# A change to a kernel

A Trainium2 kernel in raw Bass. Each change is traced through the code before it is run; then its result is given, and at the end why.

## The inputs

The reference program's inputs, by name, type and shape:

~~~text
x: float32 [12500, 128]
src: int32 [212500]
dst: int32 [212500]
edge_attr_50: float32 [212500, 50]
edge_weight: float32 [212500]
L0_gnn_mlp_w1: float32 [50, 128]
L0_gnn_mlp_b1: float32 [128]
L0_gnn_mlp_w2: float32 [128, 128]
L0_gnn_mlp_b2: float32 [128]
L0_gnn_lin1_w: float32 [128, 128]
L0_gnn_lin2_w: float32 [128, 128]
L0_gnn_lin2_b: float32 [128]
L0_gnn_lin_w: float32 [128, 128]
L0_gnn_lin_b: float32 [128]
~~~

## The kernel

This version passes the check below.

~~~python
import numpy as np
import concourse.bass as bass
from concourse import mybir
from contextlib import ExitStack
NODES = 12500
EDGES = 212500
D = 128
NG = 50
TILE = 128
NT = -(-EDGES // TILE)
QT = 4
QE = QT * TILE
NQ = -(-NT // QT)
WIN = 64
WIDE = 512
NWIDE = -(-NODES // WIDE)
CHQ = 4
ODD = 64
NCH = -(-NQ // CHQ)
LN2 = float(np.log(2.0))
CLAMP = 40.0
EPS = 1e-5
MAGIC = 12582912.0
NNC = -(-NODES // 512)
FULL = (NODES // 512) * 512
PER = FULL // TILE
NR = 16
NPC = NNC + NR
NPT = NPC * QT
def done_by(c):
    return NQ - 1 if c == NNC - 1 else min(NQ - 1, -(-(c + 1) * 512 * EDGES // (NODES * QE)) + (4 if c < NNC - 5 else 2 if c < NNC - 2 else 0))
def starts(c):
    return done_by(c) + 6
STEPS = NQ + 10
FLAG_STEP = 18
Y_POOL = 3
NFL = -(-NT // 512)
AT_STEP = {starts(c): c for c in range(NNC)}
def quad(q):
    t0 = q * QT
    n = min(QT, NT - t0)
    last = min(TILE, EDGES - (t0 + n - 1) * TILE)
    return t0, n, last
def gnn_kernel(nc, x, src_t, dst_t, dbase, ew_t, attr_t, w1, b1, w2, b2, lin1, lin2, lin2b, lin, linb, eye, win, due,
               one, zero, out):
    f32, bf16, i32 = mybir.dt.float32, mybir.dt.bfloat16, mybir.dt.int32
    ALU = mybir.AluOpType
    ACT = mybir.ActivationFunctionType
    XG_N, TB_N, X1_N, OH_N = 26, 4, 4, 3
    ST_N, XR_N = 6, 4
    AT_N = 3
    xp = nc.dram_tensor("xp_scratch", (NODES, D), f32, kind="Internal").ap()
    ctx = ExitStack()
    with ctx:
        def sb(name, shape, dt=f32):
            return ctx.enter_context(nc.sbuf_tensor(name, shape, dt))
        def ps(name):
            return ctx.enter_context(nc.psum_tensor(name, [128, 512], f32))
        def sem(name):
            return ctx.enter_context(nc.semaphore(name))
        AG = sb("AG", [128, NWIDE * WIDE])
        XR = [sb(f"XR{i}", [128, 512]) for i in range(XR_N)]
        IX = sb("IX", [128, NT], i32)
        DI = sb("DI", [128, NT], i32)
        REL = sb("REL", [128, NT])
        CC = sb("CC", [128, NT])
        CK = sb("CK", [128, NT])
        BI = sb("BI", [128, NQ], i32)
        BF = sb("BF", [128, NQ])
        FM = sb("FM", [1, 2])
        TF = sb("TF", [128, 512])
        DUE = TF[0:1, 0:NQ]
        W1 = sb("W1", [ODD + NG + 1, D])
        W2 = sb("W2", [D, D])
        L1 = sb("L1", [D, D])
        L2 = sb("L2", [D, D])
        L3 = sb("L3", [D, D])
        EYE = sb("EYE", [D, D])
        WI = sb("WI", [128, WIDE])
        B3 = sb("B3", [128, 2])
        ones = sb("ones", [128, 128], bf16)
        SCR = sb("SCR", [128, max(-(-NT // 2), NPT * 6)])
        ST = SCR[:, 0:NPT * 6].rearrange("p (t s) -> p t s", s=6)
        VB = SCR[:, 0:-(-NT // 2)].bitcast(bf16)[:, 0:NT]
        FT = sb("FT", [1, NT], i32)
        FL = sb("FL", [1, 1], i32)
        IX1 = sb("IX1", [128, 1], i32)
        D1 = sb("D1", [128, 2])
        C1 = sb("C1", [128, 1])
        BPB = sb("BPB", [128, 2, 512], bf16)
        BP = [BPB[:, i, :] for i in range(2)]
        BR = sb("BR", [128, 2, 2, D])
        AT = [sb(f"AT{i}", [ODD + NG + 1, CHQ // 2 * QE]) for i in range(AT_N)]
        TB = [sb(f"TB{i}", [128, 512]) for i in range(TB_N)]
        XG = [sb(f"XG{i}", [128, 512]) for i in range(XG_N)]
        OH = [sb(f"OH{i}", [128, QT, WIN]) for i in range(OH_N)]
        HALF = sb("HALF", [128, 1])
        MV = sb("MV", [128, NPT, 2])
        RV = sb("RV", [128, NPT])
        RS = sb("RS", [128, NPT])
        RT = sb("RT", [128, NPT])
        PX = [ps(f"PX{i}") for i in range(X1_N)]
        PW = [ps(f"PW{i}") for i in range(2)]
        PA = ps("PA")
        PF = ps("PF")
        PN = PW + [PA, PX[3]]
        ZT = [sb(f"ZT{i}", [128, 512]) for i in range(3)]
        STG = [XG[NR + i] for i in range(ST_N)]
        s_wt = sem("s_wt")
        s_tb = sem("s_tb")
        s_bs = sem("s_bs")
        s_b3 = sem("s_b3")
        s_i0 = sem("s_i0")
        s_ix = sem("s_ix")
        s_dx = sem("s_dx")
        s_xn = [sem(f"s_xn{i}") for i in range(14)]
        s_v = sem("s_v")
        s_bp = sem("s_bp")
        s_cw = sem("s_cw")
        s_cst = sem("s_cst")
        s_sin = sem("s_sin")
        s_mv = sem("s_mv")
        s_sub = sem("s_sub")
        s_ms = sem("s_ms")
        s_nw = sem("s_nw")
        s_st = sem("s_st")
        s_mn = sem("s_mn")
        s_rl = sem("s_rl")
        s_rs = sem("s_rs")
        s_ce = sem("s_ce")
        s_re = sem("s_re")
        s_pp = sem("s_pp")
        s_xe = sem("s_xe")
        s_xs = [sem(f"s_xs{i}") for i in range(ST_N)]
        s_at = [sem(f"s_at{i}") for i in range(AT_N)]
        s_x1 = sem("s_x1")
        s_ex = sem("s_ex")
        s_ln = sem("s_ln")
        s_h = sem("s_h")
        s_w = sem("s_w")
        s_oh = sem("s_oh")
        s_g = [sem(f"s_g{i}") for i in range(XG_N)]
        s_m = sem("s_m")
        s_ab = sem("s_ab")
        s_sc = sem("s_sc")
        s_ac = sem("s_ac")
        s_f1 = sem("s_f1")
        s_fc = sem("s_fc")
        s_fx = sem("s_fx")
        s_fl = sem("s_fl")
        s_fh = sem("s_fh")
        s_f2 = sem("s_f2")
        s_fo = sem("s_fo")
        s_vb = sem("s_vb")
        s_fp = sem("s_fp")
        s_ft = sem("s_ft")
        s_za = sem("s_za")
        s_zb = sem("s_zb")
        s_zg = sem("s_zg")
        s_out = [sem(f"s_out{i}") for i in range(XR_N)]
        s_xr = [sem(f"s_xr{i}") for i in range(XR_N)]
        s_az = sem("s_az")
        s_bq = sem("s_bq")
        def nodes(c):
            n0 = c * 512
            w = min(512, NODES - n0)
            return n0, w, [(o, min(TILE, w - o)) for o in range(0, w, TILE)]
        def sums(q):
            return PX[NQ % X1_N] if q == NQ - 1 else PA
        def parts(c):
            if c < NNC:
                return nodes(c)[2]
            return [(o, TILE) for o in range(0, QE, TILE)]
        def source(c):
            return AG[:, c * 512:(c + 1) * 512] if c < NNC else XG[c - NNC][:, :]
        XL = [0, 1] + list(range(2, NNC, 2)) + [NNC]
        BATCHES = [0, 2, 6, 10, 14, 18, 22, NNC] + list(range(NNC + 4, NPC, 4)) + [NPC]
        def batch(b):
            return BATCHES[b], BATCHES[b + 1], 4 * BATCHES[b], 4 * BATCHES[b + 1]
        def batch_of(c):
            return max(b for b in range(len(BATCHES) - 1) if BATCHES[b] <= c)
        X3 = x[0:FULL, :].rearrange("(p t) d -> p t d", p=TILE)
        P3 = xp[0:FULL, :].rearrange("(p t) d -> p t d", p=TILE)
        half = [OH[i][:, :, :].rearrange("p k w -> p (k w)").bitcast(bf16).rearrange("p (k i d) -> p k i d", k=2, i=2)
                for i in range(2)]
        B16 = [half[0][:, 0], half[0][:, 1], half[1][:, 0]]
        first = ExitStack()
        block = first.enter_context(nc.Block())
        @block.sync
        def _(e):
            e.dma_start(IX[:, 0:NR * QT], src_t[:, 0:NR * QT]).then_inc(s_i0, 16)
            for j in range(len(XL) - 1):
                c0, c1 = XL[j], min(XL[j + 1], FULL // 512)
                if c0 < c1:
                    e.dma_start(AG[:, c0 * 512:c1 * 512].rearrange("p (t d) -> p t d", d=D),
                                X3[:, c0 * QT:c1 * QT, :]).then_inc(s_xn[j], 16)
                if XL[j + 1] == NNC:
                    for o, m in parts(NNC - 1):
                        e.dma_start(AG[0:m, FULL + o:FULL + o + D], x[FULL + o:FULL + o + m, :]).then_inc(s_xn[j], 16)
                if j == 1:
                    e.dma_start(EYE[:, :], eye).then_inc(s_wt, 16)
                    e.dma_start(L1[:, :], lin1).then_inc(s_wt, 16)
            def keep(c):
                e.wait_ge(s_xe, c + 1)
                slot, done = STG[c % ST_N], s_xs[c % ST_N]
                if c < FULL // 512:
                    e.dma_start(P3[:, c * QT:(c + 1) * QT, :],
                                slot[:, :].rearrange("p (t d) -> p t d", d=D)).then_inc(done, 16)
                else:
                    for o, m in parts(c):
                        e.dma_start(xp[FULL + o:FULL + o + m, :], slot[0:m, o:o + D]).then_inc(done, 16)
            tables = [(CC[:, :], ew_t, s_tb), (IX[:, NR * QT:], src_t[:, NR * QT:], s_ix),
                      (B3[:, 0:1], lin2b.rearrange("(p a) -> p a", a=1), s_bs),
                      (BR[:, 0, 0, :], b2.partition_broadcast(128), s_bs),
                      (BR[:, 0, 1, :], linb.partition_broadcast(128), s_bs),
                      (DI[:, :], dst_t, s_dx), (BI[:, :], dbase.partition_broadcast(128), s_dx),
                      (W1[0:NG, :], w1, s_dx), (W1[NG:NG + 1, :], b1.rearrange("(a d) -> a d", a=1), s_dx),
                      (W1[ODD:ODD + NG, :], w1, s_dx),
                      (W1[ODD + NG:ODD + NG + 1, :], b1.rearrange("(a d) -> a d", a=1), s_dx), (W2[:, :], w2, s_dx), (WI[:, :], win, s_dx),
                      (DUE, due.rearrange("(a q) -> a q", a=1), s_dx), (L2[:, :], lin2, s_dx), (L3[:, :], lin, s_dx)]
            tables += [(AT[i][r + NG:r + NG + 1, :], one, s_dx) for i in range(AT_N) for r in (0, ODD)]
            for c in range(NNC):
                keep(c)
                if c >= 3 and c % 2 and tables:
                    for _ in range(3):
                        if tables:
                            to, frm, done = tables.pop(0)
                            e.dma_start(to, frm).then_inc(done, 16)
            assert not tables
            def load(k):
                if k >= AT_N:
                    e.wait_ge(s_x1, min(NQ, (k - AT_N + 1) * CHQ))
                for r in range(2):
                    A = AT[k % AT_N][ODD * r:ODD * r + NG, :]
                    if k < NCH - 1:
                        e.dma_start(A.rearrange("p (j e) -> p j e", e=QE),
                                    attr_t[:, k * CHQ * QE:(k + 1) * CHQ * QE].rearrange(
                                        "p (j r e) -> p r j e", r=2, e=QE)[:, r]).then_inc(s_at[k % AT_N], 16)
                    else:
                        for j in range(CHQ // 2):
                            e0 = (k * CHQ + 2 * j + r) * QE
                            w = min(QE, EDGES - e0)
                            e.dma_start(A[:, j * QE:j * QE + w], attr_t[:, e0:e0 + w]).then_inc(s_at[k % AT_N], 16)
            load(0)
            e.wait_ge(s_sub, NNC)
            e.dma_start(AG[:, :], zero.partition_broadcast(128)).then_inc(s_az, 16)
            for k in range(1, AT_N):
                load(k)
            def again(c):
                n0, w, tiles = nodes(c)
                if c >= XR_N:
                    e.wait_ge(s_out[c % XR_N], 16 * (c // XR_N))
                full = w // TILE
                slot, done = XR[c % XR_N], s_xr[c % XR_N]
                e.dma_start(slot[:, 0:full * D].rearrange("p (t d) -> p t d", d=D),
                            x[n0:n0 + full * TILE, :].rearrange("(t p) d -> p t d", p=TILE)).then_inc(done, 16)
                if w % TILE:
                    n1 = n0 + full * TILE
                    e.dma_start(slot[0:w % TILE, full * D:full * D + D], x[n1:n1 + w % TILE, :]).then_inc(done, 16)
            def store(c):
                n0, w, tiles = nodes(c)
                e.wait_ge(s_fo, c + 1)
                full = w // TILE
                e.dma_start(out[n0:n0 + full * TILE, :].rearrange("(t p) d -> p t d", p=TILE),
                            XR[c % XR_N][:, 0:full * D].rearrange("p (t d) -> p t d", d=D)
                            ).then_inc(s_out[c % XR_N], 16)
                if w % TILE:
                    n1 = n0 + full * TILE
                    e.dma_start(out[n1:n1 + w % TILE, :], XR[c % XR_N][0:w % TILE, full * D:full * D + D]
                                ).then_inc(s_out[c % XR_N], 16)
            c = r = 0
            for k in range(AT_N, NCH):
                load(k)
                while c < NNC and (k - AT_N) * CHQ >= starts(c) + 6:
                    store(c)
                    c += 1
                while r < min(NNC, c + XR_N) and (k - AT_N) * CHQ >= starts(r) - 12:
                    again(r)
                    r += 1
            for c in range(c, NNC):
                while r < min(NNC, c + XR_N):
                    again(r)
                    r += 1
                store(c)
            for i in range(XR_N):
                n = len(range(i, NNC, XR_N))
                e.wait_ge(s_out[i], 16 * n + (16 if (NNC - 1) % XR_N == i and NODES % TILE else 0))
        @block.gpsimd
        def _(e):
            e.wait_ge(s_i0, 16)
            for q in range(NR):
                t0, n, last = quad(q)
                for k in range(n):
                    e.indirect_dma_start(XG[q][:, k * D:(k + 1) * D], None, x,
                                         bass.IndirectOffsetOnAxis(ap=IX[:, t0 + k:t0 + k + 1], axis=0)
                                         ).then_inc(s_g[q], 16)
            e.wait_ge(s_ix, 16)
            for i in range(ST_N):
                n = len(range(i, NNC, ST_N))
                e.wait_ge(s_xs[i], 16 * n + (16 if (NNC - 1) % ST_N == i else 0))
            for q in range(NR, NQ):
                t0, n, last = quad(q)
                if q >= XG_N:
                    e.wait_ge(s_sc, q - XG_N + 1)
                for k in range(n):
                    p = last if k == n - 1 else TILE
                    e.indirect_dma_start(XG[q % XG_N][0:p, k * D:(k + 1) * D], None, xp,
                                         bass.IndirectOffsetOnAxis(ap=IX[0:p, t0 + k:t0 + k + 1], axis=0)
                                         ).then_inc(s_g[q % XG_N], 16)
        @block.scalar
        def _(e):
            def rstd(b):
                _, _, t0, t1 = batch(b)
                e.wait_ge(s_mv, b + 1)
                e.activation(RV[:, t0:t1], RV[:, t0:t1], ACT.Ln).then_inc(s_rl, 1)
                e.wait_ge(s_rl, b + 1)
                e.activation(RS[:, t0:t1], RV[:, t0:t1], ACT.Exp, scale=-0.5).then_inc(s_rs, 1)
            e.preload_act_table_set("natural_log_exp_and_others")
            def carry(c):
                e.wait_ge(s_pp, c + 1)
                e.wait_ge(s_nw, batch_of(c) + 1)
                if ST_N <= c < NNC:
                    e.wait_ge(s_xs[c % ST_N], 16 * (c // ST_N))
                to = STG[c % ST_N] if c < NNC else XG[c - NNC]
                for k, (o, m) in enumerate(parts(c)):
                    ins = e.activation(to[0:m, o:o + D], PN[c % 4][0:m, o:o + D], ACT.Copy,
                                       scale=RS[0:m, QT * c + k:QT * c + k + 1])
                ins.then_inc(s_xe, 1)
            def cutoff():
                e.wait_ge(s_b3, 1)
                for k in range(3):
                    row = slice(32 * k, 32 * k + 1)
                    e.activation(BP[0][row, :].rearrange("p (n d) -> p n d", d=D),
                                 B16[k][row, 0:1, :].to_broadcast([1, QT, D]), ACT.Copy).then_inc(s_bq, 1)
                    e.activation(BP[1][row, 0:D], B16[k][row, 1, :], ACT.Copy).then_inc(s_bq, 1)
                e.wait_ge(s_cst, 1)
                e.wait_ge(s_cw, 1)
                e.activation(CK[:, :], CK[:, :], ACT.Sin, scale=float(np.pi)).then_inc(s_sin, 1)
                e.wait_ge(s_sin, 1)
                e.activation(CK[:, :], CK[:, :], ACT.Square).then_inc(s_sin, 1)
                e.wait_ge(s_sin, 2)
                e.activation(CC[:, :], CK[:, :], ACT.Copy, scale=-1.0, bias=1.0).then_inc(s_sin, 1)
                e.preload_act_table_set("natural_log_exp_and_others")
            for c in range(NPC + 3):
                if c == NNC + 5:
                    cutoff()
                for b in range(len(BATCHES) - 1):
                    if c == BATCHES[b + 1] - 1:
                        rstd(b)
                if c < NPC:
                    w = parts(c)[-1][0] + parts(c)[-1][1]
                    e.wait_ge(s_ce, c + 1)
                    if c >= 3:
                        e.wait_ge(s_pp, c - 2)
                    e.activation(ZT[c % 3][:, 0:w], PX[c % 3][:, 0:w], ACT.Relu).then_inc(s_re, 1)
                if 0 <= c - 3 < NPC:
                    carry(c - 3)
            for i in range(STEPS):
                q = i
                if q < NQ:
                    t0, n, last = quad(q)
                    w = (n - 1) * TILE + last
                    T = TB[q % TB_N]
                    e.wait_ge(s_x1, q + 1)
                    if q >= TB_N:
                        e.wait_ge(s_w, q - TB_N + 1)
                    e.activation(T[:, 0:w], PX[q % X1_N][:, 0:w], ACT.Abs).then_inc(s_ab, 1)
                    e.wait_ge(s_ab, q + 1)
                    e.activation(T[:, 0:w], T[:, 0:w], ACT.Exp, scale=-1.0).then_inc(s_ex, 1)
                    e.wait_ge(s_ex, q + 1)
                    e.activation(T[:, 0:w], T[:, 0:w], ACT.Ln, scale=0.5, bias=HALF[:, :]).then_inc(s_ln, 1)
                if i - 1 in AT_STEP:
                    c = AT_STEP[i - 1]
                    n0, w, _ = nodes(c)
                    e.wait_ge(s_fc, c + 1)
                    e.activation(TF[:, 0:w], TF[:, 0:w], ACT.Exp).then_inc(s_fx, 1)
                    e.wait_ge(s_fx, c + 1)
                    e.activation(TF[:, 0:w], TF[:, 0:w], ACT.Ln, scale=0.5, bias=HALF[:, :]).then_inc(s_fl, 1)
        @block.vector
        def _(e):
            chain = [0]
            def link(ins):
                chain[0] += 1
                ins.then_inc(s_v, 1)
                e.wait_ge(s_v, chain[0])
            e.memset(HALF[:, :], 0.5).then_inc(s_cst, 1)
            e.memset(ones[:, :], 1.0).then_inc(s_cst, 1)
            link(e.memset(BPB[:, :, :], 0.0))
            e.memset(MV[:, QT * NNC - QT:QT * NNC, :], 1.0).then_inc(s_ms, 1)
            def moments(c):
                if c < NNC and c in XL:
                    e.wait_ge(s_xn[XL.index(c)], 32 if XL[XL.index(c) + 1] == NNC else 16)
                if c >= NNC:
                    e.wait_ge(s_g[c - NNC], 16 * QT)
                for k, (o, m) in enumerate(parts(c)):
                    ins = e.bn_stats(ST[0:m, QT * c + k, :], source(c)[0:m, o:o + D])
                ins.then_inc(s_st, 1)
            def means(c):
                e.wait_ge(s_st, c + 1)
                if c == NNC - 1:
                    e.wait_ge(s_ms, 1)
                for k, (o, m) in enumerate(parts(c)):
                    ins = e.bn_aggr(MV[0:m, QT * c + k, :], ST[0:m, QT * c + k, :])
                ins.then_inc(s_mn, 1)
                if c + 1 in BATCHES:
                    _, _, t0, t1 = batch(BATCHES.index(c + 1) - 1)
                    e.wait_ge(s_mn, c + 1)
                    link(e.tensor_scalar_add(RT[:, t0:t1], MV[:, t0:t1, 1], EPS))
                    e.tensor_copy(RV[:, t0:t1], RT[:, t0:t1]).then_inc(s_mv, 1)
            def center(c):
                e.wait_ge(s_mn, c + 1)
                if c >= 4:
                    e.wait_ge(s_ce, c - 3)
                for k, (o, m) in enumerate(parts(c)):
                    ins = e.tensor_scalar(TB[c % 4][0:m, o:o + D], source(c)[0:m, o:o + D],
                                          MV[0:m, QT * c + k, 0:1], None, ALU.subtract)
                ins.then_inc(s_sub, 1)
            def newton(b):
                _, _, t0, t1 = batch(b)
                e.wait_ge(s_rs, b + 1)
                link(e.tensor_tensor(RV[:, t0:t1], RS[:, t0:t1], RS[:, t0:t1], ALU.mult))
                link(e.tensor_tensor(RV[:, t0:t1], RV[:, t0:t1], RT[:, t0:t1], ALU.mult))
                link(e.tensor_scalar(RV[:, t0:t1], RV[:, t0:t1], -0.5, 1.5, ALU.mult, ALU.add))
                e.tensor_tensor(RS[:, t0:t1], RS[:, t0:t1], RV[:, t0:t1], ALU.mult).then_inc(s_nw, 1)
            def norms(a, b):
                for c in range(a, b):
                    if c == 0:
                        moments(0)
                    means(c)
                    if c + 1 < NPC:
                        moments(c + 1)
                    center(c)
                    if c + 1 in BATCHES:
                        newton(BATCHES.index(c + 1) - 1)
            norms(0, NNC)
            e.wait_ge(s_tb, 16)
            link(e.tensor_scalar(CK[:, :], CC[:, :], 0.05, MAGIC, ALU.mult, ALU.add))
            link(e.tensor_scalar_add(CK[:, :], CK[:, :], -MAGIC))
            e.scalar_tensor_tensor(out=CK[:, :], in0=CC[:, :], scalar=0.05, in1=CK[:, :],
                                   op0=ALU.mult, op1=ALU.subtract).then_inc(s_cw, 1)
            e.wait_ge(s_bs, 48)
            for k in range(3):
                src, rest = BR[:, k % 2, :, :], BR[:, 1 - k % 2, :, :]
                link(e.tensor_copy(B16[k], src))
                if k < 2:
                    link(e.tensor_tensor(rest, src, B16[k], ALU.subtract))
            e.sem_inc(s_b3)
            e.tensor_scalar_add(B3[:, 1:2], B3[:, 0:1], -LN2).then_inc(s_bp, 1)
            e.wait_ge(s_bp, 1)
            norms(NNC, NPC)
            e.wait_ge(s_sin, 3)
            e.wait_ge(s_dx, 16 * (11 + 2 * AT_N))
            e.tensor_copy(BF[:, :], BI[:, :])
            link(e.tensor_copy(REL[:, :], DI[:, :]))
            nf = NT // QT
            rel = REL[:, 0:nf * QT].rearrange("p (q t) -> p q t", t=QT)
            link(e.tensor_tensor(rel, rel, BF[:, 0:nf].unsqueeze(2).to_broadcast([128, nf, QT]), ALU.subtract))
            if NT % QT:
                link(e.tensor_scalar(REL[:, nf * QT:NT], REL[:, nf * QT:NT], BF[:, nf:nf + 1], None, ALU.subtract))
            e.wait_ge(s_bq, 6)
            e.wait_ge(s_az, 16)
            tail = EDGES - (NT - 1) * TILE
            for i in range(STEPS):
                q = i - 1
                if 0 <= q < NQ:
                    t0, n, last = quad(q)
                    w = (n - 1) * TILE + last
                    e.wait_ge(s_ln, q + 1)
                    T = TB[q % TB_N]
                    e.scalar_tensor_tensor(out=T[:, 0:w], in0=PX[q % X1_N][:, 0:w], scalar=0.0,
                                           in1=T[:, 0:w], op0=ALU.max, op1=ALU.add).then_inc(s_h, 1)
                q = i - 5
                if 0 <= q < NQ:
                    base = e.value_load(BI[0:1, q:q + 1], min_val=0, max_val=NODES - 1)
                    e.wait_ge(s_sc, q + 1)
                    if q:
                        e.wait_ge(s_ac, q)
                    A = AG[:, bass.ds(base, WIN)]
                    e.tensor_tensor(A, A, sums(q)[:, 0:WIN], ALU.add).then_inc(s_ac, 1)
                q = i - 3
                if 0 <= q < NQ:
                    t0, n, last = quad(q)
                    if q >= OH_N:
                        e.wait_ge(s_sc, q - OH_N + 1)
                    p = last if n == 1 else TILE
                    assert n == 1 or last == TILE
                    e.tensor_tensor(OH[q % OH_N][0:p, 0:n, :], WI[0:p, 0:WIN].unsqueeze(1).to_broadcast([p, n, WIN]),
                                    REL[0:p, t0:t0 + n].unsqueeze(2).to_broadcast([p, n, WIN]),
                                    ALU.is_equal).then_inc(s_oh, 1)
                q = i - 3
                if 0 <= q < NQ:
                    t0, n, last = quad(q)
                    p = last if n == 1 else TILE
                    e.wait_ge(s_w, q + 1)
                    e.wait_ge(s_g[q % XG_N], 16 * QT * (q // XG_N) + 16 * n)
                    for k in range(n):
                        G = XG[q % XG_N][0:p, k * D:(k + 1) * D]
                        ins = e.scalar_tensor_tensor(out=G, in0=PW[q % 2][0:p, k * D:(k + 1) * D],
                                                     scalar=CC[0:p, t0 + k:t0 + k + 1], in1=G,
                                                     op0=ALU.mult, op1=ALU.mult)
                    ins.then_inc(s_m, 1)
                if i == FLAG_STEP:
                    link(e.memset(CK[:, NT - 1:NT], 0.0))
                    for p, a, b in ((TILE, 0, NT - 1), (tail, NT - 1, NT)):
                        link(e.tensor_scalar(CK[0:p, a:b], REL[0:p, a:b], WIN - 0.5, None, ALU.is_gt))
                        link(e.scalar_tensor_tensor(out=CK[0:p, a:b], in0=REL[0:p, a:b], scalar=-0.5, in1=CK[0:p, a:b],
                                                    op0=ALU.is_lt, op1=ALU.add))
                    link(e.tensor_copy(VB[:, :], CK[:, :]))
                    e.tensor_tensor(CK[:, :], CK[:, :], CC[:, :], ALU.mult).then_inc(s_vb, 1)
                if 0 <= i - FLAG_STEP - 2 < NFL:
                    j = i - FLAG_STEP - 2
                    a, b = j * 512, min(NT, j * 512 + 512)
                    e.wait_ge(s_fp, j + 1)
                    link(e.tensor_copy(FT[:, a:b], PF[0:1, 0:b - a]))
                    e.sem_inc(s_ft)
                    if j == NFL - 1:
                        link(e.tensor_reduce(FM[:, 0:1], FT[:, :], mybir.AxisListType.X, ALU.max))
                        link(e.tensor_tensor(DUE, BF[0:1, :], DUE, ALU.is_lt))
                        link(e.tensor_reduce(FM[:, 1:2], DUE, mybir.AxisListType.X, ALU.max))
                        link(e.tensor_tensor(FL[:, :], FM[:, 0:1], FM[:, 1:2], ALU.max))
                if i - 4 in AT_STEP:
                    c = AT_STEP[i - 4]
                    n0, w, _ = nodes(c)
                    full = w // TILE
                    e.wait_ge(s_f2, c + 1)
                    e.wait_ge(s_xr[c % XR_N], 16 * (c // XR_N + 1) + (16 if w % TILE else 0))
                    V = XR[c % XR_N][:, 0:full * D]
                    ins = e.tensor_tensor(V, PF[:, 0:full * D], V, ALU.add)
                    if w % TILE:
                        m = w % TILE
                        V = XR[c % XR_N][0:m, full * D:full * D + D]
                        ins = e.tensor_tensor(V, PF[0:m, full * D:full * D + D], V, ALU.add)
                    ins.then_inc(s_fo, 1)
                if i - 2 in AT_STEP:
                    c = AT_STEP[i - 2]
                    n0, w, _ = nodes(c)
                    e.wait_ge(s_fl, c + 1)
                    e.scalar_tensor_tensor(out=TF[:, 0:w], in0=PF[:, 0:w], scalar=B3[:, 1:2], in1=TF[:, 0:w],
                                           op0=ALU.add, op1=ALU.max).then_inc(s_fh, 1)
                if i - 1 in AT_STEP:
                    c = AT_STEP[i - 1]
                    n0, w, _ = nodes(c)
                    e.wait_ge(s_f1, c + 1)
                    if c:
                        e.wait_ge(s_f2, c)
                    e.tensor_scalar(TF[:, 0:w], PF[:, 0:w], B3[:, 0:1], CLAMP, ALU.add, ALU.min).then_inc(s_fc, 1)
        @block.tensor
        def _(e):
            def turn(c):
                e.wait_ge(s_sub, c + 1)
                if c >= 3:
                    e.wait_ge(s_re, c - 2)
                for k, (o, m) in enumerate(parts(c)):
                    ins = e.transpose(PX[c % 3][:, o:o + m], TB[c % 4][0:m, k * D:(k + 1) * D], EYE[0:m, 0:m])
                ins.then_inc(s_ce, 1)
            e.wait_ge(s_wt, 32)
            turn(0)
            for c in range(NPC):
                if c + 1 < NPC:
                    turn(c + 1)
                e.wait_ge(s_re, c + 1)
                if c >= 4:
                    e.wait_ge(s_xe, c - 3)
                for k, (o, m) in enumerate(parts(c)):
                    ins = e.matmul(PN[c % 4][0:m, k * D:(k + 1) * D], ZT[c % 3][:, o:o + m], L1[:, :],
                                   start=True, stop=True)
                ins.then_inc(s_pp, 1)
            e.wait_ge(s_dx, 16 * (11 + 2 * AT_N))
            e.wait_ge(s_bp, 1)
            e.wait_ge(s_bq, 6)
            e.wait_ge(s_cst, 2)
            for i in range(STEPS):
                q = i
                if q < NQ and q % 2 == 0:
                    k = q // CHQ
                    e.wait_ge(s_at[k % AT_N], 32 * (k // AT_N + 1) + (32 if k == NCH - 1 else 0))
                    if q < X1_N:
                        e.wait_ge(s_re, NPC)
                        e.wait_ge(s_xe, NPC)
                    else:
                        e.wait_ge(s_h, q - X1_N + 2)
                    o = (q % CHQ) // 2 * QE
                    _, n, last = quad(q + 1)
                    w = [QE, (n - 1) * TILE + last]
                    turns = [(0, 0), (0, 1), (1, 0), (1, 1)] if w[1] == QE else [(0, 0), (1, 0), (0, 1), (1, 1)]
                    for half, r in turns:
                        a = half * QE // 2
                        b = min(a + QE // 2, w[r])
                        if a < b:
                            K = slice(ODD * r, ODD * r + NG + 1)
                            ins = e.matmul(PX[(q + r) % X1_N][:, a:b], W1[K, :], AT[k % AT_N][K, o + a:o + b],
                                           start=(a == 0), stop=(b == w[r]))
                            if b == w[r]:
                                ins.then_inc(s_x1, 1)
                q = i - 2
                if 0 <= q < NQ:
                    t0, n, last = quad(q)
                    e.wait_ge(s_h, q + 1)
                    if q < 2:
                        e.wait_ge(s_xe, NPC)
                    p = last if n == 1 else TILE
                    P = PW[q % 2]
                    if q >= 2:
                        e.wait_ge(s_m, q - 1)
                    e.matmul(P[0:p, 0:n * D], ones[:, 0:p], BP[0][:, 0:n * D], start=True, stop=False,
                             skip_group_check=True)
                    for k in range(n):
                        ins = e.matmul(P[0:p, k * D:(k + 1) * D], TB[q % TB_N][:, k * TILE:k * TILE + p], W2[:, :],
                                       start=False, stop=(k == n - 1), skip_group_check=True)
                    ins.then_inc(s_w, 1)
                q = i - 4
                if 0 <= q < NQ:
                    t0, n, last = quad(q)
                    e.wait_ge(s_m, q + 1)
                    e.wait_ge(s_oh, q + 1)
                    if 0 < q < NQ - 1:
                        e.wait_ge(s_ac, q)
                    for k in range(n):
                        p = last if k == n - 1 else TILE
                        for f in (0, D // 2):
                            ins = e.matmul(sums(q)[f:f + D // 2, 0:WIN], XG[q % XG_N][0:p, k * D + f:k * D + f + D // 2],
                                           OH[q % OH_N][0:p, k, :], start=(k == 0), stop=(k == n - 1))
                    ins.then_inc(s_sc, 1)
                if 0 <= i - FLAG_STEP - 1 < NFL:
                    j = i - FLAG_STEP - 1
                    a, b = j * 512, min(NT, j * 512 + 512)
                    if j == 0:
                        e.wait_ge(s_vb, 1)
                    else:
                        e.wait_ge(s_ft, j)
                    e.matmul(PF[0:1, 0:b - a], ones[:, 0:1], VB[:, a:b], start=True, stop=True).then_inc(s_fp, 1)
                if i - 3 in AT_STEP:
                    c = AT_STEP[i - 3]
                    n0, w, tiles = nodes(c)
                    e.wait_ge(s_fh, c + 1)
                    for j, (o, m) in enumerate(tiles):
                        e.matmul(PF[0:m, j * D:(j + 1) * D], ones[:, 0:m], BP[1][:, 0:D], start=True, stop=False)
                        ins = e.matmul(PF[0:m, j * D:(j + 1) * D], TF[:, o:o + m], L3[:, :],
                                       start=False, stop=True)
                    ins.then_inc(s_f2, 1)
                if i in AT_STEP:
                    c = AT_STEP[i]
                    n0, w, _ = nodes(c)
                    e.wait_ge(s_ac, done_by(c) + 1)
                    e.wait_ge(s_fo, c)
                    e.matmul(PF[:, 0:w], L2[:, :], AG[:, n0:n0 + w], start=True, stop=True).then_inc(s_f1, 1)
        first.close()
        tail = EDGES - (NT - 1) * TILE
        flagged = nc.values_load(FL[0:1, 0:1], min_val=0, max_val=TILE)
        with nc.If(flagged > 0):
            nc.vector.tensor_copy(REL[:, :], DI[:, :])
            nc.all_engine_barrier()
            def fix(t, p):
                i = nc.sync.dma_start(AT[0][0:NG, 0:p], attr_t[:, bass.ds(t * TILE, p)])
                i.then_inc(s_za, 16)
                nc.sync.wait_ge(s_za, 16)
                nc.sync.sem_clear(s_za)
                nc.vector.tensor_copy(IX1[:, :], IX[:, bass.ds(t, 1)])
                nc.vector.tensor_copy(D1[:, 0:1], REL[:, bass.ds(t, 1)])
                nc.vector.tensor_copy(C1[:, :], CK[:, bass.ds(t, 1)])
                nc.all_engine_barrier()
                g = nc.gpsimd.indirect_dma_start(XG[0][0:p, 0:D], None, xp,
                                                 bass.IndirectOffsetOnAxis(ap=IX1[0:p, 0:1], axis=0))
                g.then_inc(s_zg, 16)
                nc.gpsimd.wait_ge(s_zg, 16)
                nc.gpsimd.dma_reset(range(s_zg.num, s_zg.num + 1))
                nc.gpsimd.sem_clear(s_zg)
                nc.tensor.matmul(PX[0][:, 0:p], W1[0:NG + 1, :], AT[0][0:NG + 1, 0:p], start=True, stop=True)
                nc.all_engine_barrier()
                T = TB[0][:, 0:p]
                nc.scalar.activation(T, PX[0][:, 0:p], ACT.Abs)
                nc.all_engine_barrier()
                nc.scalar.activation(T, T, ACT.Exp, scale=-1.0)
                nc.all_engine_barrier()
                nc.scalar.activation(T, T, ACT.Ln, scale=0.5, bias=HALF[:, :])
                nc.all_engine_barrier()
                nc.vector.scalar_tensor_tensor(out=T, in0=PX[0][:, 0:p], scalar=0.0, in1=T,
                                               op0=ALU.max, op1=ALU.add)
                nc.all_engine_barrier()
                nc.tensor.matmul(PW[0][0:p, 0:D], ones[:, 0:p], BP[0][:, 0:D], start=True, stop=False)
                nc.tensor.matmul(PW[0][0:p, 0:D], T, W2[:, :], start=False, stop=True)
                nc.all_engine_barrier()
                nc.vector.tensor_tensor(XG[0][0:p, 0:D], PW[0][0:p, 0:D], XG[0][0:p, 0:D], ALU.mult)
                nc.all_engine_barrier()
                with nc.Fori(0, NWIDE) as j:
                    nc.vector.tensor_scalar(TB[1][0:p, :], WI[0:p, :], D1[0:p, 0:1], C1[0:p, 0:1],
                                            ALU.is_equal, ALU.mult)
                    nc.all_engine_barrier()
                    nc.tensor.matmul(PA[:, :], XG[0][0:p, 0:D], TB[1][0:p, :], start=True, stop=True)
                    nc.vector.tensor_scalar_add(D1[:, 1:2], D1[:, 0:1], -float(WIDE))
                    nc.all_engine_barrier()
                    A = AG[:, bass.ds(j * WIDE, WIDE)]
                    nc.vector.tensor_tensor(A, A, PA[:, :], ALU.add)
                    nc.vector.tensor_copy(D1[:, 0:1], D1[:, 1:2])
                    nc.all_engine_barrier()
            with nc.Fori(0, NT - 1) as t:
                found = nc.values_load(FT[0:1, bass.ds(t, 1)], min_val=0, max_val=TILE)
                with nc.If(found > 0):
                    fix(t, TILE)
            found = nc.values_load(FT[0:1, NT - 1:NT], min_val=0, max_val=TILE)
            with nc.If(found > 0):
                fix(NT - 1, tail)
            nc.all_engine_barrier()
            def close(n0, w):
                full = w // TILE
                m = w % TILE
                R = TB[1]
                nc.sync.dma_start(R[:, 0:full * D].rearrange("p (t d) -> p t d", d=D),
                                  x[bass.ds(n0, full * TILE), :].rearrange("(t p) d -> p t d", p=TILE)
                                  ).then_inc(s_za, 16)
                if m:
                    nc.sync.dma_start(R[0:m, full * D:full * D + D], x[bass.ds(n0 + full * TILE, m), :]
                                      ).then_inc(s_zb, 16)
                    nc.sync.wait_ge(s_zb, 16)
                nc.sync.wait_ge(s_za, 16)
                nc.sync.sem_clear(s_za)
                nc.tensor.matmul(PF[:, 0:w], L2[:, :], AG[:, bass.ds(n0, w)], start=True, stop=True)
                nc.all_engine_barrier()
                T = TF[:, 0:w]
                nc.vector.tensor_scalar(T, PF[:, 0:w], B3[:, 0:1], CLAMP, ALU.add, ALU.min)
                nc.all_engine_barrier()
                nc.scalar.activation(T, T, ACT.Exp)
                nc.all_engine_barrier()
                nc.scalar.activation(T, T, ACT.Ln, scale=0.5, bias=HALF[:, :])
                nc.all_engine_barrier()
                nc.vector.scalar_tensor_tensor(out=T, in0=PF[:, 0:w], scalar=B3[:, 1:2], in1=T,
                                               op0=ALU.add, op1=ALU.max)
                nc.all_engine_barrier()
                parts = [(k, TILE) for k in range(full)] + ([(full, m)] if m else [])
                for k, p in parts:
                    nc.tensor.matmul(PW[0][0:p, k * D:(k + 1) * D], ones[:, 0:p], BP[1][:, 0:D],
                                     start=True, stop=False)
                    nc.tensor.matmul(PW[0][0:p, k * D:(k + 1) * D], TF[:, k * TILE:k * TILE + p], L3[:, :],
                                     start=False, stop=True)
                nc.all_engine_barrier()
                for a, b, p in [(0, full * D, TILE)] + ([(full * D, full * D + D, m)] if m else []):
                    nc.vector.tensor_tensor(R[0:p, a:b], PW[0][0:p, a:b], R[0:p, a:b], ALU.add)
                nc.all_engine_barrier()
                nc.sync.dma_start(out[bass.ds(n0, full * TILE), :].rearrange("(t p) d -> p t d", p=TILE),
                                  R[:, 0:full * D].rearrange("p (t d) -> p t d", d=D)).then_inc(s_za, 16)
                if m:
                    nc.sync.dma_start(out[bass.ds(n0 + full * TILE, m), :], R[0:m, full * D:full * D + D]
                                      ).then_inc(s_zb, 16)
                    nc.sync.wait_ge(s_zb, 32)
                nc.sync.wait_ge(s_za, 16)
                nc.sync.sem_clear(s_za)
                nc.all_engine_barrier()
            with nc.Fori(0, NODES // 512) as c:
                close(c * 512, 512)
            close(NODES // 512 * 512, NODES % 512)
def kernel(**inputs):
    import numpy as _np
    import concourse.bacc as _bacc
    from concourse import mybir as _mybir
    from concourse.bass_utils import run_bass_kernel_spmd as _run
    def tiles(a):
        a = _np.asarray(a)
        a = _np.concatenate([a, _np.zeros(NT * TILE - EDGES, a.dtype)])
        return _np.ascontiguousarray(a.reshape(NT, TILE).T)
    g = {k: _np.asarray(v) for k, v in inputs.items()}
    arrays = {
        "x": g["x"],
        "src_t": tiles(g["src"]),
        "dst_t": tiles(g["dst"]),
        "dbase": _np.ascontiguousarray(g["dst"][::QE]),
        "ew_t": tiles(g["edge_weight"]),
        "attr_t": _np.ascontiguousarray(g["edge_attr_50"].T),
        "w1": g["L0_gnn_mlp_w1"],
        "b1": g["L0_gnn_mlp_b1"],
        "w2": g["L0_gnn_mlp_w2"],
        "b2": g["L0_gnn_mlp_b2"],
        "lin1": g["L0_gnn_lin1_w"],
        "lin2": g["L0_gnn_lin2_w"],
        "lin2b": g["L0_gnn_lin2_b"],
        "lin": g["L0_gnn_lin_w"],
        "linb": g["L0_gnn_lin_b"],
        "eye": _np.eye(D, dtype=_np.float32),
        "due": _np.array([512 * sum(done_by(c) < q for c in range(NNC - 1)) for q in range(NQ)], _np.float32),
        "zero": _np.zeros((NWIDE * WIDE,), _np.float32),
        "one": _np.ones((1, CHQ // 2 * QE), _np.float32),
        "win": _np.tile(_np.arange(WIDE, dtype=_np.float32), (TILE, 1)),
    }
    nc = _bacc.Bacc("TRN2", target_bir_lowering=False, num_devices=1)
    args = {n: nc.dram_tensor(n, a.shape, _mybir.dt.from_np(a.dtype), kind="ExternalInput").ap()
            for n, a in arrays.items()}
    args["out"] = nc.dram_tensor("out", (NODES, D), _mybir.dt.float32, kind="ExternalOutput").ap()
    gnn_kernel(nc, **args)
    r = _run(nc, [arrays], core_ids=[0])
    return r.results[0]["out"]
~~~

## The check

Each version is built for the chip and then run in the instruction-level simulator with its race detector on. The run must end, and the outputs must be finite and agree with the reference within bounds. A version can fail by a data race, a semaphore race, a deadlock, NaN or inf, wrong values, a read of memory that it has not written, or a refusal by the build. The simulator fills memory that was never written with NaN and refuses most reads of bytes that still belong to an earlier tile.

## Change 1, to the kernel above

~~~diff
--- before.py
+++ after.py
@@ -30,7 +30,7 @@
 def done_by(c):
     return NQ - 1 if c == NNC - 1 else min(NQ - 1, -(-(c + 1) * 512 * EDGES // (NODES * QE)) + (4 if c < NNC - 5 else 2 if c < NNC - 2 else 0))
 def starts(c):
-    return done_by(c) + 6
+    return done_by(c) + (6 if done_by(c) % 2 else 7)
 STEPS = NQ + 10
 FLAG_STEP = 18
 Y_POOL = 3
@@ -41,12 +41,19 @@
     n = min(QT, NT - t0)
     last = min(TILE, EDGES - (t0 + n - 1) * TILE)
     return t0, n, last
+ROWS = 28
+NH = (NCH - 3 - 2) * ROWS // TILE
+HQ = {28 + (j + 1) * TILE * CHQ // ROWS: j for j in range(NH) if 28 + (j + 1) * TILE * CHQ // ROWS < NQ - 2}
+HQ[NQ - 1] = len(HQ)
+HAND = sorted(HQ)
+NH = len(HAND)
+END = (NH - 1) * TILE + quad(NQ - 1)[2]
 def gnn_kernel(nc, x, src_t, dst_t, dbase, ew_t, attr_t, w1, b1, w2, b2, lin1, lin2, lin2b, lin, linb, eye, win, due,
-               one, zero, out):
+               one, zero, src_h, out):
     f32, bf16, i32 = mybir.dt.float32, mybir.dt.bfloat16, mybir.dt.int32
     ALU = mybir.AluOpType
     ACT = mybir.ActivationFunctionType
-    XG_N, TB_N, X1_N, OH_N = 26, 4, 4, 3
+    XG_N, TB_N, X1_N, OH_N = 26, 4, 4, 6
     ST_N, XR_N = 6, 4
     AT_N = 3
     xp = nc.dram_tensor("xp_scratch", (NODES, D), f32, kind="Internal").ap()
@@ -95,6 +102,8 @@
         XG = [sb(f"XG{i}", [128, 512]) for i in range(XG_N)]
         OH = [sb(f"OH{i}", [128, QT, WIN]) for i in range(OH_N)]
         HALF = sb("HALF", [128, 1])
+        SI = sb("SI", [NH, TILE], i32)
+        HT = [sb(f"HT{i}", [128, D]) for i in range(2)]
         MV = sb("MV", [128, NPT, 2])
         RV = sb("RV", [128, NPT])
         RS = sb("RS", [128, NPT])
@@ -160,13 +169,23 @@
         s_out = [sem(f"s_out{i}") for i in range(XR_N)]
         s_xr = [sem(f"s_xr{i}") for i in range(XR_N)]
         s_az = sem("s_az")
+        s_si = sem("s_si")
+        s_r = [sem(f"s_r{i}") for i in range(2)]
         s_bq = sem("s_bq")
         def nodes(c):
             n0 = c * 512
             w = min(512, NODES - n0)
             return n0, w, [(o, min(TILE, w - o)) for o in range(0, w, TILE)]
         def sums(q):
-            return PX[NQ % X1_N] if q == NQ - 1 else PA
+            if q >= NQ - 2:
+                return PX[q % X1_N][:, 0:WIN]
+            return PA[:, q % 2 * WIN:q % 2 * WIN + WIN]
+        def filled(q):
+            return 16 * sum(quad(p)[1] - (p in HQ) for p in range(q % XG_N, q + 1, XG_N))
+        def rows(q, k):
+            if q in HQ and k == 0:
+                return HT[HQ[q] % 2]
+            return XG[q % XG_N][:, k * D:(k + 1) * D]
         def parts(c):
             if c < NNC:
                 return nodes(c)[2]
@@ -268,9 +287,28 @@
                     n1 = n0 + full * TILE
                     e.dma_start(out[n1:n1 + w % TILE, :], XR[c % XR_N][0:w % TILE, full * D:full * D + D]
                                 ).then_inc(s_out[c % XR_N], 16)
+            e.dma_start(SI[:, :], src_h).then_inc(s_si, 16)
+            e.wait_ge(s_si, 16)
+            for i in range(ST_N):
+                n = len(range(i, NNC, ST_N))
+                e.wait_ge(s_xs[i], 16 * n + (16 if (NNC - 1) % ST_N == i else 0))
+            def fetch(a, b):
+                n = a
+                while n < b:
+                    j, p = n // TILE, n % TILE
+                    m = min(8 - n % 8, b - n)
+                    if p == 0 and j >= 2:
+                        e.wait_ge(s_sc, HAND[j - 2] + 1)
+                    _, at = nc.values_load_multi_w_load_instructions(
+                        SI[j:j + 1, p:p + m], engines=[mybir.EngineType.SP], min_val=0, max_val=NODES - 1,
+                        skip_runtime_bounds_check_because="src holds node numbers, which are below NODES")
+                    for i, v in enumerate(at):
+                        e.dma_start(HT[j % 2][p + i:p + i + 1, :], xp[bass.ds(v, 1), :]).then_inc(s_r[j % 2], 16)
+                    n += m
             c = r = 0
             for k in range(AT_N, NCH):
                 load(k)
+                fetch(min(END, (k - AT_N) * ROWS), min(END, (k - AT_N + 1) * ROWS))
                 while c < NNC and (k - AT_N) * CHQ >= starts(c) + 6:
                     store(c)
                     c += 1
@@ -302,7 +340,7 @@
                 t0, n, last = quad(q)
                 if q >= XG_N:
                     e.wait_ge(s_sc, q - XG_N + 1)
-                for k in range(n):
+                for k in range(q in HQ, n):
                     p = last if k == n - 1 else TILE
                     e.indirect_dma_start(XG[q % XG_N][0:p, k * D:(k + 1) * D], None, xp,
                                          bass.IndirectOffsetOnAxis(ap=IX[0:p, t0 + k:t0 + k + 1], axis=0)
@@ -469,36 +507,38 @@
                     T = TB[q % TB_N]
                     e.scalar_tensor_tensor(out=T[:, 0:w], in0=PX[q % X1_N][:, 0:w], scalar=0.0,
                                            in1=T[:, 0:w], op0=ALU.max, op1=ALU.add).then_inc(s_h, 1)
-                q = i - 5
-                if 0 <= q < NQ:
-                    base = e.value_load(BI[0:1, q:q + 1], min_val=0, max_val=NODES - 1)
-                    e.wait_ge(s_sc, q + 1)
+                pair = [q for q in (i - 6, i - 5) if i % 2 == 0 and 0 <= q < NQ - 2]
+                pair += [i - 5] if NQ - 2 <= i - 5 < NQ else []
+                at = [e.value_load(BI[0:1, q:q + 1], min_val=0, max_val=NODES - 1) for q in pair]
+                for q, base in zip(pair, at):
+                    e.wait_ge(s_sc, q + 1 if q >= NQ - 2 else q + 2 - q % 2)
                     if q:
                         e.wait_ge(s_ac, q)
                     A = AG[:, bass.ds(base, WIN)]
-                    e.tensor_tensor(A, A, sums(q)[:, 0:WIN], ALU.add).then_inc(s_ac, 1)
-                q = i - 3
-                if 0 <= q < NQ:
-                    t0, n, last = quad(q)
-                    if q >= OH_N:
-                        e.wait_ge(s_sc, q - OH_N + 1)
-                    p = last if n == 1 else TILE
-                    assert n == 1 or last == TILE
-                    e.tensor_tensor(OH[q % OH_N][0:p, 0:n, :], WI[0:p, 0:WIN].unsqueeze(1).to_broadcast([p, n, WIN]),
-                                    REL[0:p, t0:t0 + n].unsqueeze(2).to_broadcast([p, n, WIN]),
-                                    ALU.is_equal).then_inc(s_oh, 1)
+                    e.tensor_tensor(A, A, sums(q), ALU.add).then_inc(s_ac, 1)
                 q = i - 3
                 if 0 <= q < NQ:
                     t0, n, last = quad(q)
                     p = last if n == 1 else TILE
                     e.wait_ge(s_w, q + 1)
-                    e.wait_ge(s_g[q % XG_N], 16 * QT * (q // XG_N) + 16 * n)
+                    e.wait_ge(s_g[q % XG_N], filled(q))
+                    if q in HQ:
+                        e.wait_ge(s_r[HQ[q] % 2], 16 * (TILE * (HQ[q] // 2) + (last if q == NQ - 1 else TILE)))
                     for k in range(n):
-                        G = XG[q % XG_N][0:p, k * D:(k + 1) * D]
+                        G = rows(q, k)[0:p, :]
                         ins = e.scalar_tensor_tensor(out=G, in0=PW[q % 2][0:p, k * D:(k + 1) * D],
                                                      scalar=CC[0:p, t0 + k:t0 + k + 1], in1=G,
                                                      op0=ALU.mult, op1=ALU.mult)
-                    ins.then_inc(s_m, 1)
+                        if k == n - 1:
+                            ins.then_inc(s_m, 1)
+                        if k == 0:
+                            if q >= OH_N:
+                                e.wait_ge(s_sc, q - OH_N + 1)
+                            assert n == 1 or last == TILE
+                            e.tensor_tensor(OH[q % OH_N][0:p, 0:n, :],
+                                            WI[0:p, 0:WIN].unsqueeze(1).to_broadcast([p, n, WIN]),
+                                            REL[0:p, t0:t0 + n].unsqueeze(2).to_broadcast([p, n, WIN]),
+                                            ALU.is_equal).then_inc(s_oh, 1)
                 if i == FLAG_STEP:
                     link(e.memset(CK[:, NT - 1:NT], 0.0))
                     for p, a, b in ((TILE, 0, NT - 1), (tail, NT - 1, NT)):
@@ -608,17 +648,19 @@
                         ins = e.matmul(P[0:p, k * D:(k + 1) * D], TB[q % TB_N][:, k * TILE:k * TILE + p], W2[:, :],
                                        start=False, stop=(k == n - 1), skip_group_check=True)
                     ins.then_inc(s_w, 1)
-                q = i - 4
-                if 0 <= q < NQ:
+                pair = [q for q in (i - 5, i - 4) if i % 2 and 0 <= q < NQ - 2]
+                pair += [i - 4] if NQ - 2 <= i - 4 < NQ else []
+                for q in pair:
                     t0, n, last = quad(q)
                     e.wait_ge(s_m, q + 1)
                     e.wait_ge(s_oh, q + 1)
-                    if 0 < q < NQ - 1:
+                    if q >= 2 and q % 2 == 0 and q < NQ - 2:
                         e.wait_ge(s_ac, q)
                     for k in range(n):
                         p = last if k == n - 1 else TILE
                         for f in (0, D // 2):
-                            ins = e.matmul(sums(q)[f:f + D // 2, 0:WIN], XG[q % XG_N][0:p, k * D + f:k * D + f + D // 2],
+                            ins = e.matmul(sums(q)[f:f + D // 2, :],
+                                           rows(q, k)[0:p, f:f + D // 2],
                                            OH[q % OH_N][0:p, k, :], start=(k == 0), stop=(k == n - 1))
                     ins.then_inc(s_sc, 1)
                 if 0 <= i - FLAG_STEP - 1 < NFL:
@@ -776,6 +818,7 @@
         "linb": g["L0_gnn_lin_b"],
         "eye": _np.eye(D, dtype=_np.float32),
         "due": _np.array([512 * sum(done_by(c) < q for c in range(NNC - 1)) for q in range(NQ)], _np.float32),
+        "src_h": _np.ascontiguousarray(tiles(g["src"]).T[[q * QT for q in HAND]]),
         "zero": _np.zeros((NWIDE * WIDE,), _np.float32),
         "one": _np.ones((1, CHQ // 2 * QE), _np.float32),
         "win": _np.tile(_np.arange(WIDE, dtype=_np.float32), (TILE, 1)),
~~~

### Trace

1. The hunks, in order.
 - `starts(c)`: 6 or 7 steps after `done_by(c)`, always giving an odd step.
 - `ROWS`, `NH`, `HQ`, `HAND`, `END`: a set of quads whose tile k=0 is fetched row by row by SP.
 - `OH_N` 3 to 6; new SBUF `SI` and `HT` (2 slots); new semaphores `s_si` and `s_r` (2).
 - `sums`: two column windows of PA, with PX[2] and PX[3] for the last two quads. New helpers `filled` and `rows`.
 - Sync: waits on `s_xs`, then `fetch`, placed inside the `load(k)` loop.
 - Gpsimd: skips k=0 of `HQ` quads.
 - Vector: adds in pairs, with the OH build moved inside the product loop.
 - Tensor: scatters in pairs at odd steps.
 - Host: `src_h`.

2. Constants. NT = ceil(212500/128) = 1661, NQ = 416, NCH = 104, NNC = 25. Quad 415 has n=1 and last=20. The first `NH` is 99*28//128 = 21. The keys are 28 + (j+1)*512//28: 46, 64, 82, 101, ... up to 412 for j=20. Key 415 maps to 21, so NH = 22 and END = 21*128+20 = 2708. The loop offers 101*28 = 2828 rows, which covers END.

3. Space, in bytes per partition.
 - AG 51200, XR 8192, five NT tables 33220, BI and BF 3328, TF 2048, weights with EYE 3072, WI 2048: 103108.
 - ones 256, SCR 3936, FT 6644, BPB 2048, BR 2048, AT 12288, TB 8192, XG 53248: 88660, running total 191768.
 - OH 6144, SI 512, HT 1024, MV 1312, RV/RS/RT 1968, ZT 6144: 17104, running total 208872. The scalar-sized tensors add 40, giving 208912.
 - The usable size that the Trainium skill gives in its SBUF page is about 208 KiB, or 212992. About 4080 bytes remain, and alignment of small tensors costs far less. It fits. The named semaphores number 109, under the 256 on the core, of which some are reserved.

4. Paired PSUM windows. Quads q and q+1 share bank PA in different columns. Does the second group's `start` spoil the first? The first group has issued all its tiles before the second starts, and the Trainium skill's PSUM page says `first_mm` clears bits, not data. The finished columns survive. Vector reads only after `s_sc` reaches `q + 2 - q % 2`, so both groups are complete. PE rewrites PA at even q only after `e.wait_ge(s_ac, q)`. No bank conflict arises here.

5. Last quads. 414 goes to PX[2] and 415 to PX[3], which also held their own x1. PE waits `s_m` q+1, which follows `s_w` and hence `s_h` q+1, so the x1 readers are done. Later x1 writes do not exist. PE scatters 412/413 at step 417, 414 at 418 and 415 at 419; vector adds at 418, 419 and 420. The `s_ac` counts match.

6. OH ring. Slot q%6 is rebuilt after `s_sc` reaches q-5, meaning that quad q-6 has been scattered. For q=9 at vector step 12 the value 4 comes from PE step 7. For q=415 the `s_m` increment precedes the OH build, but PE also waits `s_oh`. Ordered.

7. Gather counts. `filled(q)` sums the actual gathers of one slot, subtracting one per `HQ` quad; gpsimd starts at `k = (q in HQ)`. For q=415 no gather is issued and the count stays at the previous total. Consistent.

8. Chunk ends. For odd d=21, `starts` is 27; the vector add of pair (20,21) is at step 26, before PE step 27. For even d=408, pair (408,409) is added at vector step 414 and PE reads at 415. Sound.

9. HT filling. HT[j%2] rows arrive on `s_r[j%2]`, and the consumer waits for 16*(128*(j//2)+128), with 20 in place of the last 128 for quad 415. Reuse waits `e.wait_ge(s_sc, HAND[j - 2] + 1)` at p == 0. The xp rows are complete because SP waits on all `s_xs` first. Data ordering is right. The open question is whether SP, which also feeds the attribute tiles, can block on that wait while PE still needs a later `load`.

10. First reuse, j=2, n=256. This falls in iteration k=12, rows 252 to 279. SP has issued `load(12)`, which serves quads 48 to 51. It waits `s_sc >= 47` (HAND[0]=46). PE scatters pair (46,47) at odd step i with i-5=46, so step 51. Before that, step 50 needs x1 of q=50, chunk 12, which is loaded. Tile 0 (rows 0 to 127) was issued by k=7. This wait is satisfied, with no slack.

11. Second reuse, j=3, n=384. Iteration k=16 calls `fetch(364, 392)`, which contains 384. `load(16)` precedes it, so chunks up to 16 are issued, covering quads up to 67. SP now waits `s_sc >= HAND[1] + 1` = 65.

12. Who supplies 65? Quad 64 is even, so its pair (64,65) is scattered at PE step 69. PE runs step 68 first, and its first block has q=68, even, k=17: `e.wait_ge(s_at[k % AT_N], 32 * (k // AT_N + 1) + ...)` becomes s_at[2] >= 192. Slot 2 receives chunks 2, 5, 8, 11, 14 and 17, each adding 32. Without chunk 17 it holds 160.

13. Can chunk 17 be issued otherwise? `load` is called only on the sync queue, and `load(17)` is the next loop trip, after `fetch` returns. SP waits for `s_sc` 65; PE stops at step 68 with `s_sc` at 64, since step 67 scattered (62,63). Neither moves: a closed cycle, and it does not depend on timing.

14. Does any earlier item break the cycle? PE order within a step is fixed, with x1 before scatter. The wait guards the first row of each tile from the third on and is unconditional for j >= 2. Output chunks before this point start at step 27 and need `again(0)`, issued at k=7, and stores issued in order, so they do not stop the kernel sooner.

15. Remaining places. The SI slices hold at most 8 values and never cross a tile because 8 divides 128; SI row 21 exists. `src_h` has 22 rows of 128. The register-load helper's internals are not printed, and no refusal follows from the lines.

16. Weighing. Steps 3 to 9 show no data fault. Steps 11 to 13 give a cycle certain on every schedule: SP waits on the scatter of quad 64 before loading chunk 17, which PE needs at step 68, ahead of that scatter at step 69. The forecast is a hang in the main block.

Verdict before the run: it deadlocks (chance of passing: 4 in 100).

### Result

The version deadlocked.

~~~text
DeadlockException: Deadlock detected!
simulate(): machine quiescent with 7 timeline(s) still parked — deadlock:
  Core 0: PE waits for DVE, DVE waits for SP, SP waits for PE.
  The program has branches, so an instruction said to be still to come may never run.
  Core 0: PE is stuck at I-42074 (EventSemaphore, just before kernel.py:645): s_h (Sem150) is 49 and must be >= 50. DVE I-30730 (TensorScalarPtr, kernel.py:508) would add 1, but comes 1 instruction after I-30728, where DVE is stuck; 366 more instructions would add to it.
  Core 0: DVE is stuck at I-30728 (TensorTensor, kernel.py:568): s_xr1 (Sem201) is 0 and must be >= 16. SP I-2193 (DMACopy, kernel.py:274) would add 16, but comes 52 instructions after I-2028, where SP is stuck; 5 more instructions would add to it.
  Core 0: SP is stuck at I-2028 (TensorLoad, kernel.py:302): s_sc (Sem181) is 46 and must be >= 47. PE I-42090 (Matmult, kernel.py:662) would add 1, but comes 14 instructions after I-42074, where PE is stuck; 369 more instructions would add to it.
  Core 0: PL is stuck at I-20845 (RegisterMove, just before kernel.py:345): s_sc (Sem181) is 46 and must be >= 47. PE I-42090 (Matmult, kernel.py:662) would add 1, but comes 14 instructions after I-42074, where PE is stuck; 369 more instructions would add to it.
  Core 0: ACT is stuck at I-26060 (EventSemaphore, just before kernel.py:405): s_x1 (Sem147) is 52 and must be >= 53. PE I-42105 (Matmult, kernel.py:631) would add 1, but comes 27 instructions after I-42074, where PE is stuck; 363 more instructions would add to it.
~~~

## Trying a fix

At k=12, SP runs `fetch(252, 279)`-range rows up to 279 before `again`, and tile 2 at row 256 waits `s_sc` >= 47 from `HAND[0]`, 46. Quad 46 is scattered at PE step 51, where PE first needs `s_h` 50 from DVE step 50. DVE is at step 49 (`starts(1)` is 45), wanting `s_xr1` 16 from `again(1)`; that also falls in k=12, since 36 >= 33 while 32 is not, but after `fetch`. Step 10 missed this; steps 11 to 13 describe a second cycle through the same wait. The change made two `HT` slots, so reuse waits too late a scatter. A repair must free slots earlier: a third slot makes tile j wait for tile j-3. Merely moving `again` would leave the cycle at chunk 17.

~~~diff
--- before.py
+++ after.py
@@ -104,5 +104,5 @@
         HALF = sb("HALF", [128, 1])
         SI = sb("SI", [NH, TILE], i32)
-        HT = [sb(f"HT{i}", [128, D]) for i in range(2)]
+        HT = [sb(f"HT{i}", [128, D]) for i in range(3)]
         MV = sb("MV", [128, NPT, 2])
         RV = sb("RV", [128, NPT])
@@ -171,5 +171,5 @@
         s_az = sem("s_az")
         s_si = sem("s_si")
-        s_r = [sem(f"s_r{i}") for i in range(2)]
+        s_r = [sem(f"s_r{i}") for i in range(3)]
         s_bq = sem("s_bq")
         def nodes(c):
@@ -185,5 +185,5 @@
         def rows(q, k):
             if q in HQ and k == 0:
-                return HT[HQ[q] % 2]
+                return HT[HQ[q] % 3]
             return XG[q % XG_N][:, k * D:(k + 1) * D]
         def parts(c):
@@ -298,11 +298,11 @@
                     j, p = n // TILE, n % TILE
                     m = min(8 - n % 8, b - n)
-                    if p == 0 and j >= 2:
-                        e.wait_ge(s_sc, HAND[j - 2] + 1)
+                    if p == 0 and j >= 3:
+                        e.wait_ge(s_sc, HAND[j - 3] + 1)
                     _, at = nc.values_load_multi_w_load_instructions(
                         SI[j:j + 1, p:p + m], engines=[mybir.EngineType.SP], min_val=0, max_val=NODES - 1,
                         skip_runtime_bounds_check_because="src holds node numbers, which are below NODES")
                     for i, v in enumerate(at):
-                        e.dma_start(HT[j % 2][p + i:p + i + 1, :], xp[bass.ds(v, 1), :]).then_inc(s_r[j % 2], 16)
+                        e.dma_start(HT[j % 3][p + i:p + i + 1, :], xp[bass.ds(v, 1), :]).then_inc(s_r[j % 3], 16)
                     n += m
             c = r = 0
@@ -524,5 +524,5 @@
                     e.wait_ge(s_g[q % XG_N], filled(q))
                     if q in HQ:
-                        e.wait_ge(s_r[HQ[q] % 2], 16 * (TILE * (HQ[q] // 2) + (last if q == NQ - 1 else TILE)))
+                        e.wait_ge(s_r[HQ[q] % 3], 16 * (TILE * (HQ[q] // 3) + (last if q == NQ - 1 else TILE)))
                     for k in range(n):
                         G = rows(q, k)[0:p, :]
~~~

Tile 3 now waits at k=16 for quad 46, scattered at PE step 51, while chunk 16 carries PE to step 67 and `again(1)` is already issued. Later tiles keep about the same margin. The slot costs 512 bytes, taking the trace's total to 209424 of about 208 KiB, and one semaphore. Tile 21 uses slot 0 after seven full tiles, so its count is 16*(7*128+20). The main risk is a late fault that the deadlock hid. Chance of passing: 85 in 100.

The patched version passed the check.

The run confirms that the third `HT` slot removes the deadlock, and the check found no other fault behind it on the paths that ran; it was not run on a chip. The patch cures the fault and gives up 512 bytes per partition and one semaphore; the row fetch, pairing and `OH_N` stay. That moving `again` alone would fail is read from the code, not run. "`fetch(252, 279)`-range rows" misquotes the call `fetch(252, 280)`. "A repair must free slots earlier" is too strong: the third slot frees no tile earlier but lets the wait name an earlier scatter, and starting the row fetches later in the queue is another way to try (not run).

## Why change 1 failed

The deciding rule, in-order waits per engine, comes from the code and the message: whatever stands behind a stalled `fetch` on SP waits with it. Before the change the gathers waited for `s_sc` on the gpsimd queue, and no SP wait named `s_sc`. In the patched version `load(16)` has already seen `s_x1` 56, issued at PE step 54, so tile 3's wait blocks nothing. The Trainium skill's hang page lists unsatisfiable semaphore waits as a cause of hangs, so a chip would hang too (not run).

The trace in hindsight. The forecast was right, but by another cycle than the one that stopped the run. Step 10 found the wait that hung, then closed it: "This wait is satisfied, with no slack" is false, since it checked PE's chunk 12 but not DVE's residual input. Step 14 is false in "they do not stop the kernel sooner": it looked at `again(0)` alone. The wait of steps 11 to 13 for `s_sc` 65 does close a cycle by the code but was not reached (not run). Step 13 is false in "PE stops at step 68 with `s_sc` at 64": `again(2)`, first due at k=16, also stands after `fetch` in trip 16, and `starts(2)` is 61, so DVE would stop at step 65 on its `s_xr` wait and PE at step 67 on `s_h` 66, with `s_sc` at 62. Step 16 is false where it makes that cycle the certain one: on every schedule SP stops earlier, at the wait for `s_sc` 47. The patched version lacks that cycle: its wait for 65 belongs to tile 4, in trip 21.

To carry over. When a blocking wait is put into a queue that also issues other engines' inputs, list every DMA and every increment behind it in that queue and check that none is needed, through any engine, before the awaited increment; a wait already implied by an earlier one on that queue is safe.
